# A change to a kernel

A Trainium2 kernel in raw Bass. Each change is traced through the code before it is run; then its result is given, and at the end why.

## The inputs

The reference program's inputs, by name, type and shape:

~~~text
x: float32 [4, 1024, 256]
cond_1024: float32 [4, 256]
ctx_1024: float32 [4, 77, 256]
mask_BxS2_bf1: bool [4, 77]
mask_SxS_bk0: bool [1024, 1024]
L0_xcond_adaLN_W: float32 [256, 2304]
L0_xcond_adaLN_b: float32 [2304]
L0_xcond_norm1_w: float32 [256]
L0_xcond_qkv_W: float32 [256, 768]
L0_xcond_attn_out_W: float32 [256, 256]
L0_xcond_normc_w: float32 [256]
L0_xcond_cq_W: float32 [256, 256]
L0_xcond_ck_W: float32 [256, 256]
L0_xcond_cv_W: float32 [256, 256]
L0_xcond_co_W: float32 [256, 256]
L0_xcond_norm2_w: float32 [256]
L0_xcond_mlp_W1: float32 [256, 1024]
L0_xcond_mlp_b1: float32 [1024]
L0_xcond_mlp_W2: float32 [1024, 256]
L0_xcond_mlp_b2: float32 [256]
L1_xcond_ln_gamma: float32 [256]
L1_xcond_ln_beta: float32 [256]
L1_xcond_Wq: float32 [256, 256]
L1_xcond_Wk: float32 [256, 256]
L1_xcond_Wv: float32 [256, 256]
L1_xcond_router_W: float32 [768, 3]
L1_xcond_router_b: float32 [3]
L1_xcond_e_w1: float32 [3, 768, 512]
L1_xcond_e_b1: float32 [3, 512]
L1_xcond_e_w2: float32 [3, 512, 256]
L1_xcond_e_b2: float32 [3, 256]
L1_xcond_gate_w1: float32 [768, 256]
L1_xcond_gate_b1: float32 [256]
L1_xcond_gate_w2: float32 [256, 256]
L1_xcond_gate_b2: float32 [256]
L1_xcond_out_w: float32 [256, 256]
L1_xcond_out_b: float32 [256]
L2_xcond_W_mod: float32 [256, 1536]
L2_xcond_b_mod: float32 [1536]
L2_xcond_W_qkv: float32 [256, 768]
L2_xcond_b_qkv: float32 [768]
L2_xcond_W_proj: float32 [256, 256]
L2_xcond_b_proj: float32 [256]
L2_xcond_W_qc: float32 [256, 256]
L2_xcond_b_qc: float32 [256]
L2_xcond_W_kvc: float32 [256, 512]
L2_xcond_b_kvc: float32 [512]
L2_xcond_W_cproj: float32 [256, 256]
L2_xcond_b_cproj: float32 [256]
L2_xcond_W_mlp1: float32 [256, 1024]
L2_xcond_b_mlp1: float32 [1024]
L2_xcond_W_mlp2: float32 [1024, 256]
L2_xcond_b_mlp2: float32 [256]
L3_xcond_Wq: float32 [256, 256]
L3_xcond_bq: float32 [256]
L3_xcond_Wkv: float32 [256, 512]
L3_xcond_bkv: float32 [512]
L3_xcond_Wp: float32 [256, 256]
L3_xcond_bp: float32 [256]
L3_xcond_Wss_q: float32 [256, 512]
L3_xcond_bss_q: float32 [512]
L3_xcond_Wss_kv: float32 [256, 512]
L3_xcond_bss_kv: float32 [512]
~~~

## The kernel

This version passes the check below. Parts that the changes do not touch are left out, as marked.

~~~python
from contextlib import ExitStack
import numpy as np
import concourse.bass as bass
from concourse import mybir
F32 = mybir.dt.float32
BF16 = mybir.dt.bfloat16
FP8 = mybir.dt.float8e4
U8 = mybir.dt.uint8
ALU = mybir.AluOpType
ACT = mybir.ActivationFunctionType
AX = mybir.AxisListType
P = 128
NB, SEQ, D = 4, 1024, 256
NT = SEQ // P
KT = D // P
H, HD = 16, 16
HG = 4
NG = H // HG
HALF = 512
NH = SEQ // HALF
# ... lines 21 to 26 left out
ROPE_N = SEQ // 2
# ... lines 28 to 34 left out
LIVE = 2
LIVE_W = NT // LIVE
PACE, PACE_FEW = 0.84, 0.8
MASKED = -float(2 ** 100)
MOD0, MOD2, MODQ, MODK = 0, 9 * D, 15 * D, 17 * D
MODN = 19 * D
# ... lines 41 to 49 stand in the diff
        ctx.enter_context(nc.allow_non_contiguous_dma(reason="vectors by feature, a few hundred elements each"))
        def sb(name, shape, dt=F32):
            return ctx.enter_context(nc.sbuf_tensor(name, shape, dt))
        def sem(name):
            return ctx.enter_context(nc.semaphore(name))
        X = sb("x_tok", [P, NB * NT, D])
        XN = sb("xn_tok", [P, NT, D])
        XT = sb("x_T", [P, KT, SEQ])
        BIG = sb("big", [P, 16384])
        PR = sb("probs", [P, 2, HG, SEQ])
        V = sb("v_self", [P, NT, H, 32])
        W = sb("weights", [P, 4096])
        MM = sb("mask_T", [P, NT, SEQ], FP8)
        VG = sb("v_group", [P, NT, HG, 32])
        OT = sb("o_T", [P, SEQ])
# ... lines 65 to 69 left out
        ident = sb("ident", [P, P])
        identb = sb("ident_b", [P, P], BF16)
# ... lines 72 to 77 left out
        ST = sb("bn_stats", [P, NT, 6])
        MV = sb("mean_var", [P, NT, 2])
        RS = sb("rstd", [P, NT])
        MHALF = sb("minus_half", [P, NT])
        NMP = sb("max_halves", [P, HG, NT, NH])
# ... lines 83 to 87 left out
        condT = sb("cond_T", [P, KT, NB])
        csT = sb("silu_cond_T", [P, KT, NB])
        A1 = sb("l1_scores_w", [P, KT, NB, NC + E3])
        V1T = sb("l1_v_T", [P, KT, NB, NC])
        NMK = sb("ring_marks", [P, 2])
        AKV = sb("l3_kv_scale", [P, KT, NB])
# ... lines 94 to 100 stand in the diff
        bigb = BIG[:, :].bitcast(BF16)
        QS = bigb[:, 0:16384].rearrange("p (h n) -> p h n", h=H)
        KS = bigb[:, 16384:32768].rearrange("p (h n) -> p h n", h=H)
        HT = BIG[:, 0:8192].rearrange("p (m n) -> p m n", m=MT_)
# ... lines 105 to 119 left out
        xnf = XN[:, :, :].rearrange("p a b -> p (a b)")
        COS, SIN = xnf[:, 0:ROPE_N], xnf[:, ROPE_N:2 * ROPE_N]
# ... lines 122 to 129 left out
        CXT = xnf[:, 0:3 * KT * CTX].rearrange("p (v k n) -> p v k n", v=3, k=KT)
# ... lines 131 to 135 left out
        KCF = BIG[:, 0:3072].rearrange("p (l k b n) -> p l k b n", l=3, k=KT, b=NB)
        KCR = BIG[:, 3072:6144].rearrange("p (l k b n) -> p l k b n", l=3, k=KT, b=NB)
        KCP = BIG[:, 6144:10752].bitcast(BF16).rearrange("p (a l k b n) -> p a l k b n", a=3, l=3, k=KT, b=NB)
# ... lines 139 to 145 stand in the diff
        MRZ = NMT[0:NB, 0:64].bitcast(BF16)
        FEW_T, FEW_D, FEW_Q = NMP[:, 0], NMP[:, 1, :, 0], NMP[:, 2, 0, 0:1]
        FEW = NMP[0:1, 3, 0, 0:1].bitcast(mybir.dt.int32)
# ... lines 149 to 162 left out
        mmf = MM[:, :, :].rearrange("p a b -> p (a b)").bitcast(F32)
# ... lines 164 to 181 left out
        QKd = nc.dram_tensor("qk_parts", [3, 2 * D, SEQ], BF16, kind="Internal").ap()
        KCd = nc.dram_tensor("kc_parts", [3, 3, D, NB * P], BF16, kind="Internal").ap()
        VCd = nc.dram_tensor("vc_rows", [3, NB, P, H * 32], F32, kind="Internal").ap()
        MODd = nc.dram_tensor("mod_rows", [NB, MODN], F32, kind="Internal").ap()
        MKd = nc.dram_tensor("mask_rows", [2, NB, P], BF16, kind="Internal").ap()
# ... lines 187 to 193 stand in the diff
        qk_ps, qk_t, qk_f, qk_h, qk_r, qk_m, qk_l, qk_out, cq_out = sems("qk_", "ps products full high rest middle low out cross_out")
        cs_in, krow_in, cst_a, cst_b = sems("", "cos_sin_in const_rows_in cross_stack0_in cross_stack1_in")
        stack_in = [sem(f"stack_in{g}") for g in range(NG)]
        v_ps, v_sb, vg_in, ring_full, ring_free = sems("", "v_ps v_rows v_group_in ring_full ring_free")
        nm_done, nmt_sb, nm_p1, nm_p2, nm_p3, nm_p4, nm_in = sems("nm_", "done turned high rest middle low in")
        st_full, ex_done, pv_done, acc_out, rec_done, at_done = sems("", "scores_T_full exp_done pv_done acc_out recip_done att_rows")
        c_full, c_free, c_nmT, c_nmt, c_p1, c_p2, c_p3, c_p4, c_nm_in = sems("c_", "max_full max_free nm_turned nm_sb nm_high nm_rest nm_middle nm_low nm_in")
        c_st, c_ex, c_pv, c_acc, c_tp, c_rec, c_at, kc_in = sems("c_", "scores_full exp_done pv_done acc_out turned recip att_rows kc_in")
        o_tp, o_xt_a, o_xt_d, o_ps, o_done = sems("o_", "turned xT_act xT_dve ps added")
        gate_in, bias_in, wg_done, bg_done, biased = sems("", "gate_in bias_in w_gated bias_gated biased")
        mg_in, mw_in, m_ps, m_h, m_ops, m_done, m_w2g, m_bg, m_biased = sems("m_", "gate_in w_in ps hidden out_ps added w2_gated bias_gated biased")
        v_zero, v_one, few_own = sems("", "v_zeroed v_ones few_differences")
        (e_v1b, e_ve, e_vesb, e_sc, e_mx, e_mxs, e_rl, e_px, e_sr, e_pxn, e_pt, e_ptsb, e_rt, e_r1, e_r2, e_r3, e_rex, e_r4, e_r5, e_rp, e_rpt, e_rptsb, e_hps, e_hsb, e_ops,
         e_ho, e_rot, e_rx_a, e_rx_d, e_fin, e_tg, e_yg, e_fd, e_pro, e_prd) = sems(
            "e_", "v_batch ve_ps ve_sb scores max max_scaled logits exp recip probs_n turned turned_sb router r_sum r_max r_shift r_exp r_den r_recip r_probs r_turned r_turned_sb "
# ... lines 209 to 224 stand in the diff
            return ap.rearrange("(c p) -> p c", p=P)
        def rowsview(ap):
            return ap.rearrange("(k p) m -> p k m", p=P)
# ... lines 228 to 232 left out
        def norm(l, b, i):
            return {0: 3 * b, 1: b + 12, 2: 3 * b + 16, 3: b + 28}[l] + i
# ... lines 235 to 238 left out
        def outs(l, b, i):
            return {0: 2 * b, 2: 2 * b + 8, 3: b + 16}[l] + i
# ... lines 241 to 248 left out
        def biases(l, b, i):
            return {2: 2 * b, 3: b + 8}[l] + i
        def key_tiles(few):
            return list(range(NT - LIVE, NT)) if few else list(range(NT))
# ... lines 253 to 258 left out
        def ring_order(few, with_max, with_tail):
            units = max_uses(few) if with_max else []
            at = min(len(units), 3 if few else 8)
            return units[:at] + ([("tail",)] if with_tail else []) + units[at:] + ([("nm",)] if with_max else [])
# ... lines 263 to 293 left out
                return s * RINGN + PRO
            return s * RINGN + PRO + (BODY - 2) + (g - 1) * BODY
        @block.sync
# ... lines 297 to 302 stand in the diff
            sp.dma_start(MWB[:, :, MODK:MODN], rowsview(io[L3 + "Wss_kv"])).then_inc(modw_in, 16)
            for a, z, n in ((MOD0, MOD2, L0 + "adaLN_b"), (MOD2, MODQ, L2 + "b_mod"), (MODQ, MODK, L3 + "bss_q"), (MODK, MODN, L3 + "bss_kv")):
                sp.dma_start(MBIAS[:, a:z], bcast(io[n], NB)).then_inc(modw_in, 16)
# ... lines 306 to 314 left out
            sp.dma_start(MRU, io["cross_mask"]).then_inc(maskrow_in, 16)
# ... lines 316 to 323 left out
            for b in range(NB):
                sp.dma_start(X[:, b * NT:(b + 1) * NT, :], io["x"][b].rearrange("(t p) d -> p t d", p=P)).then_inc(x_in, 16)
# ... lines 326 to 328 left out
            sp.wait_ge(dve_prep, at(DVE_PREP, "mod_b"))
            sp.dma_start(MODd, MROW).then_inc(mod_out, 16)
            sp.wait_ge(dve_prep, at(DVE_PREP, "kc_parts"))
            for a in range(3):
                for l in range(3):
                    sp.dma_start(KCd[a, l].rearrange("(k p) n -> p k n", p=P), KCP[:, a, l].rearrange("p k b n -> p k (b n)")).then_inc(kc_out, 16)
            for l in range(3):
                sp.wait_ge(dve_prep, at(DVE_PREP, f"vc_{l}"))
                sp.dma_start(VCd[l].rearrange("b p n -> p b n"), VCS.rearrange("p b h d -> p b (h d)")).then_inc(vc_out, 16)
# ... lines 338 to 347 stand in the diff
            sp.wait_ge(mrow_out, 2 * 16)
            sp.wait_ge(pe_prep, len(PE_PREP))
            sp.wait_ge(dve_prep, len(DVE_PREP))
            def load_gate(l, b, chunk, dst, done):
                base = {0: MOD0, 2: MOD2}[l]
                sp.dma_start(dst[:, :], MODd[bass.ds(b, 1), base + chunk * D:base + (chunk + 1) * D].broadcast_to([P, D])).then_inc(done, 16)
            def self_dma(l, b):
                s, n = selfs(l, b), norm(l, b, 0)
# ... lines 356 to 380 left out
            def cross_dma(l, b):
                c, n = crosses(l, b), norm(l, b, 0 if l == 3 else 1)
# ... lines 383 to 389 left out
                for r in range(6):
                    sp.dma_start(KC[r * HD:(r + 1) * HD, :, :], KCd[K_PARTS[r], li][:, bass.ts(b, P)].rearrange("(h d) n -> d h n", d=HD)).then_inc(kc_in, 16)
                sp.dma_start(KC[MASK_ROW:MASK_ROW + 1, :, :], MKd[0 if l == 0 else 1, bass.ds(b, 1), :].rearrange("a (c n) -> a c n", c=1).broadcast_to([1, H, P])).then_inc(kc_in, 16)
                sp.dma_start(KC[MAX_ROW:ROWS, :, :], io["k_rows"][1:4, 0:H * P].rearrange("r (h n) -> r h n", h=H)).then_inc(kc_in, 16)
                sp.dma_start(VC[:, :, :], VCd[li, bass.ds(b, 1)].rearrange("a p (h d) -> p (a h) d", h=H)).then_inc(kc_in, 16)
# ... lines 395 to 438 left out
            with sp.Fori(0, NB) as b:
                cross_dma(3, b)
                sp.wait_ge(o_done, outs(3, b, 0) * 4 + 4)
                sp.dma_start(io["y"][bass.ds(b, 1)].rearrange("a (t p) d -> p (a t) d", p=P), X[:, bass.ts(b, NT), :]).then_inc(y_out, 16)
            sp.wait_ge(y_out, 16 * NB)
        @block.tensor
        def _(pe):
            def mm(out, lhsT, rhs, first=True, last=True):
                return pe.matmul(out, lhsT, rhs, start=first, stop=last)
            pe.wait_ge(cond_in, 16)
            pe.wait_ge(const_in, 16)
# ... lines 450 to 455 stand in the diff
            for i in range(10):
                if i == 5:
                    pe.wait_ge(dve_prep, at(DVE_PREP, "mod_a"))
                lo, hi = mod_chunks[i]
                for kt in range(KT):
                    last = mm(PS[0:NB, 1 + i % 5, 0:hi - lo], (condT if hi <= MOD2 else csT)[:, kt, :], MWB[:, kt, lo:hi], kt == 0, kt == 1)
                if i in (4, 9):
                    last.then_inc(pe_prep, 1)
            pe.wait_ge(dve_prep, at(DVE_PREP, "mod_b"))
            for c in range(MODN // P):
                last = pe.transpose(PS[:, 0, c * NB:(c + 1) * NB], MROW[:, c * P:(c + 1) * P], ident[0:NB, 0:NB])
            last.then_inc(pe_prep, 1)
            pe.wait_ge(dve_prep, at(DVE_PREP, "ctx_rows"))
            for v in range(3):
                for kt in range(KT):
                    for b in range(NB):
                        last = pe.transpose(PS[:, 1 + v * KT + kt, b * NC:(b + 1) * NC], CTK[:, v, b, kt * P:(kt + 1) * P], ident[0:NC, 0:NC])
            last.then_inc(pe_prep, 1)
            pe.wait_ge(dve_prep, at(DVE_PREP, "ctx_T"))
            for l in range(3):
                for m in range(KT):
                    for kt in range(KT):
                        last = mm(PS[:, 1 + l * KT + m, 0:CTX], KCW[:, l, kt, m * P:(m + 1) * P], CXT[:, l, kt, :], kt == 0, kt == 1)
            last.then_inc(pe_prep, 1)
            pe.wait_ge(dve_prep, at(DVE_PREP, "kc"))
            pe.wait_ge(l1w_in, 7 * 16)
            for i, w in enumerate((W1K, W1V)):
                for m in range(KT):
                    for kt in range(KT):
                        last = mm(PS[:, 1 + i * KT + m, 0:CTX], w[:, kt, m * P:(m + 1) * P], CXT[:, 0, kt, :], kt == 0, kt == 1)
            last.then_inc(pe_prep, 1)
            for m in range(KT):
                for kt in range(KT):
                    last = pe.transpose(PS[:, 5, (m * KT + kt) * P:(m * KT + kt + 1) * P], W1Q[:, kt, m * P:(m + 1) * P], ident[:, :])
            last.then_inc(pe_prep, 1)
            pe.wait_ge(dve_prep, at(DVE_PREP, "wq_T"))
            for m in range(KT):
                for kt in range(KT):
                    last = mm(PS[:, 6 + m, 0:CTX], W1QT[:, kt, m * P:(m + 1) * P], K1T[:, kt, :], kt == 0, kt == 1)
            last.then_inc(pe_prep, 1)
            pe.wait_ge(dve_prep, at(DVE_PREP, "l1_kv"))
            for l in range(3):
                if l:
                    pe.wait_ge(dve_prep, at(DVE_PREP, f"vc_{l - 1}"))
                for b in range(NB):
# ... lines 501 to 514 stand in the diff
                    pe.wait_ge(ln_norm, n * 8 + t + 1)
                    for ft in range(KT):
                        last = pe.transpose(PS[:, ft * 2 + t // 4, (t % 4) * P:(t % 4 + 1) * P], XN[:, t, ft * P:(ft + 1) * P], ident[:, :])
                    if t % 4 == 3:
                        last.then_inc(ln_tp, 1)
            def project_pe(n, tiles, free, f0):
                for i, (w, col, rot) in enumerate(tiles):
                    for hf in range(NH):
# ... lines 523 to 529 left out
                        for kt in range(KT):
                            last = mm(PS[:, bank, :], w[:, kt, col:col + P], XT[:, kt, hf * HALF:(hf + 1) * HALF], kt == 0, kt == 1)
                        if rot is not None:
                            for kt in range(KT):
                                last = mm(PS[:, bank + 1, :], Wrot[:, kt, rot:rot + P], XT[:, kt, hf * HALF:(hf + 1) * HALF], kt == 0, kt == 1)
                        last.then_inc(qk_ps, 1)
            def self_pe(l, b):
                s, n = selfs(l, b), norm(l, b, 0)
                tiles = [(Wqkv, m * P + a * D, (m * P + a * D) if l == 0 else None) for m in range(KT) for a in range(2)]
                project_pe(n, tiles, qk_t if l == 0 else qk_f, 8 * b if l == 0 else qsteps(l, b, 0))
                for t in range(NT):
                    for kt in range(KT):
                        last = mm(PS[:, t // 2, (t % 2) * D:(t % 2 + 1) * D], XT[:, kt, t * P:(t + 1) * P], Wqkv[:, kt, 2 * D:3 * D], kt == 0, kt == 1)
# ... lines 543 to 553 left out
            def attend_pe(l, s, few):
# ... lines 555 to 566 left out
                def ring_op(op, ring, g):
# ... lines 568 to 570 left out
                    elif op[0] == "nm":
                        pe.wait_ge(nm_done, s * NG + g + 1)
                        pe.transpose(PS[0:HG * NT, 0, 0:P], NMG[:, :], ident[:, :]).then_inc(ring_full, 2)
# ... lines 574 to 660 left out
            def cross_pe(l, b):
# ... lines 662 to 675 left out
                pe.transpose(PS[:, 0, 0:P], NM[:, :, :].rearrange("p h t -> p (h t)"), ident[:, :]).then_inc(c_nmT, 1)
# ... lines 677 to 734 left out
            pe.wait_ge(pool_prep, POOL_WROT)
# ... lines 736 to 749 left out
            def layer1_pe(b):
# ... lines 751 to 777 left out
                def hidden(q, w, col):
# ... lines 779 to 783 left out
                    mm(PS[:, 4 + q % 4, :], VE[:, col:col + P], PT[0:NC, hf * HALF:(hf + 1) * HALF], False, True).then_inc(e_hps, 1)
# ... lines 785 to 815 left out
                for i in range(4):
# ... lines 817 to 821 left out
                    for t in (2 * i, 2 * i + 1):
                        c0 = (t % 2) * D
                        for kt in range(KT):
                            mm(PS[:, 4 + (i % 2) * 2, c0:c0 + D], XT[:, kt, t * P:(t + 1) * P], OW[:, kt, :], kt == 0, False)
                        mm(PS[:, 4 + (i % 2) * 2, c0:c0 + D], PTR[:, t * P:(t + 1) * P], B2O, False, True)
                        for kt in range(KT):
                            mm(PS[:, 5 + (i % 2) * 2, c0:c0 + D], GT[:, kt, t * P:(t + 1) * P], GW2[:, kt, :], kt == 0, False)
                        last = mm(PS[:, 5 + (i % 2) * 2, c0:c0 + D], ONE, GB2, False, True)
# ... lines 830 to 836 left out
            with pe.Fori(0, NB) as b:
                norm_pe(norm(3, b, 0))
# ... lines 839 to 841 left out
        def _(dve):
            def step(ins, name):
                ins.then_inc(dve_prep, 1)
                assert done.append(name) is None and DVE_PREP[len(done) - 1] == name, name
            def wait(name):
                dve.wait_ge(dve_prep, at(DVE_PREP, name))
            done = []
            dve.memset(CRS[:, :, :], 0.0)
            dve.memset(MRZ, 0.0)
# ... lines 851 to 856 stand in the diff
                    dve.wait_ge(pe_prep, at(PE_PREP, "mod_a" if i == 0 else "mod_b"))
                last = dve.tensor_tensor(MROW[:, lo:hi], PS[0:NB, 1 + i % 5, 0:hi - lo], MBIAS[:, lo:hi], ALU.add)
                if i in (4, 9):
                    step(last, "mod_a" if i == 4 else "mod_b")
            dve.wait_ge(pe_prep, at(PE_PREP, "mod_T"))
            step(dve.tensor_copy(MODC[:, :, :], PS[:, 0, 0:MODN // P * NB].rearrange("p (c b) -> p c b", b=NB)), "mod_T")
            dve.wait_ge(small_in, 15 * 16)
            wait("mod_T")
            for n, scale, shift in ((0, MOD0 + D, MOD0), (1, MOD0 + 4 * D, MOD0 + 3 * D), (2, MOD0 + 7 * D, MOD0 + 6 * D), (3, None, None),
                                    (4, MOD2 + D, MOD2), (5, None, None), (6, MOD2 + 4 * D, MOD2 + 3 * D), (7, MODQ, MODQ + D)):
                for kt in range(KT):
                    A, B = AB[:, n, kt, 0, :], AB[:, n, kt, 1, :]
                    if n < 3:
                        dve.tensor_scalar(A, MODC[:, scale // P + kt, :], 1.0, LNW[:, n, kt:kt + 1], ALU.add, ALU.mult)
                    elif n == 3:
                        dve.tensor_scalar(A, MODC[:, 0, :], 0.0, LNW[:, 3, kt:kt + 1], ALU.mult, ALU.add)
                    elif n == 5:
                        dve.memset(A, 1.0)
                    else:
                        dve.tensor_scalar(A, MODC[:, scale // P + kt, :], 1.0, None, ALU.add)
                    if n == 3:
                        last = dve.tensor_scalar(B, MODC[:, 0, :], 0.0, LNW[:, 4, kt:kt + 1], ALU.mult, ALU.add)
# ... lines 879 to 882 left out
            step(last, "ab")
            dve.wait_ge(ctx_in, 5 * 16)
            for b in range(NB):
                last = dve.bn_stats(CST[:, b, :], CTK[:, 0, b, :])
            step(last, "ctx_stats")
            wait("ctx_stats")
# ... lines 889 to 892 left out
            dve.wait_ge(pool_prep, POOL_CTX)
# ... lines 894 to 897 left out
            dve.wait_ge(pe_prep, at(PE_PREP, "ctx_T"))
# ... lines 899 to 905 left out
            dve.wait_ge(pe_prep, at(PE_PREP, "kc"))
            dve.wait_ge(pool_prep, POOL_ZERO)
# ... lines 908 to 915 left out
            wait("kc")
            full, rest = BIG[:, 0:3072], BIG[:, 3072:6144]
            part = [BIG[:, 6144 + a * 1536:6144 + (a + 1) * 1536].bitcast(BF16) for a in range(3)]
            step(dve.tensor_copy(part[0], full), "kc_high")
            wait("kc_high")
            step(dve.tensor_tensor(rest, full, part[0], ALU.subtract), "kc_rest")
            wait("kc_rest")
            step(dve.tensor_copy(part[1], rest), "kc_middle")
            wait("kc_middle")
            step(dve.tensor_tensor(part[2], rest, part[1], ALU.subtract), "kc_parts")
            dve.wait_ge(pe_prep, at(PE_PREP, "l1_kv"))
# ... lines 927 to 929 left out
            step(last, "l1_kv")
            dve.wait_ge(pe_prep, at(PE_PREP, "wq_T"))
            step(dve.tensor_copy(W1QT.rearrange("p k m -> p (k m)"), PS[:, 5, :]), "wq_T")
            dve.wait_ge(pe_prep, at(PE_PREP, "l1_a"))
            for m in range(KT):
                last = dve.tensor_copy(A1[:, m, :, 0:NC], PS[:, 6 + m, 0:CTX].rearrange("p (b n) -> p b n", b=NB))
            step(last, "l1_a")
            for l in range(3):
                dve.wait_ge(pe_prep, at(PE_PREP, f"vc_{l}"))
                if l:
                    dve.wait_ge(vc_out, l * 16)
                for b in range(NB):
# ... lines 942 to 944 left out
                    else:
                        last = dve.tensor_tensor(VCS[0:NC, b, :, 0:HD], src, (BV, BV3)[l - 1][0:NC, :].rearrange("p (h d) -> p h d", h=H), ALU.add)
                step(last, f"vc_{l}")
            dve.wait_ge(maskrow_in, 16)
            dve.memset(MRF[:, NC:P], 0.0)
            step(dve.tensor_copy(MRF[:, 0:NC], MRU), "mask_row_f")
# ... lines 951 to 987 stand in the diff
                    last = dve.bn_aggr(MV[:, t, :], ST[:, t, :])
                last.then_inc(ln_mv, 1)
                dve.wait_ge(ln_rs, n + 1)
                for t in range(NT):
                    dve.tensor_scalar(XN[:, t, :], x[:, t, :], MV[:, t, 0:1], RS[:, t:t + 1], ALU.subtract, ALU.mult).then_inc(ln_norm, 1)
                for hf in range(NH):
                    dve.wait_ge(ln_tp, n * 2 + hf + 1)
                    dve.tensor_scalar(XT[:, 1, hf * HALF:(hf + 1) * HALF], PS[:, 2 + hf, :], AB[:, ln, 1, 0, bass.ds(b, 1)], AB[:, ln, 1, 1, bass.ds(b, 1)],
                                      ALU.mult, ALU.add).then_inc(ln_xt_d, 1)
            def parts_dve(q0, st, steps):
                if 1 <= st <= steps:
# ... lines 999 to 1002 left out
                    dve.tensor_tensor(RR[:, k % 2, :], FR[:, k % 2, :], QKP[:, 0, k // 2, (k % 2) * HALF:(k % 2 + 1) * HALF], ALU.subtract).then_inc(qk_r, 1)
                if 2 <= st <= steps + 1:
                    k = st - 2
                    dve.wait_ge(qk_m, q0 + k + 1)
                    dve.tensor_tensor(QKP[:, 2, k // 2, (k % 2) * HALF:(k % 2 + 1) * HALF], RR[:, k % 2, :], QKP[:, 1, k // 2, (k % 2) * HALF:(k % 2 + 1) * HALF],
                                      ALU.subtract).then_inc(qk_l, 1)
            def self_dve(l, b):
# ... lines 1010 to 1012 left out
                for st in range(10):
                    if l == 0 and st < 8:
# ... lines 1015 to 1018 left out
                        dve.tensor_tensor(T12[:, 0, :], PS[:, bank, :], COS, ALU.mult)
                        dve.tensor_tensor(T12[:, 1, :], PS[:, bank + 1, :], SIN, ALU.mult).then_inc(qk_t, 1)
                        dve.wait_ge(qk_t, b * 8 + st + 1)
                        dve.tensor_tensor(FR[:, st % 2, :], T12[:, 0, :], T12[:, 1, :], ALU.add).then_inc(qk_f, 1)
# ... lines 1023 to 1039 left out
            def attend_dve(s, few):
                def ring_op(op, ring, g):
                    if op[0] == "max":
# ... lines 1043 to 1047 left out
                        else:
                            last = dve.tensor_reduce(NMP[:, j, qt, hf:hf + 1], PS[:, ring.bank(), :], AX.X, ALU.max, negate=True)
# ... lines 1050 to 1058 left out
                    else:
# ... lines 1060 to 1064 left out
                        for t in range(NT):
                            src = PS[:, t // 4, :].rearrange("p (t j m) -> p t j m", t=4, j=HG)
                            last = dve.tensor_tensor(XN[:, t, bass.ts(g, HG * HD)].rearrange("p (j d) -> p j d", j=HG), src[:, t % 4, :, 0:HD],
                                                     REC[:, t, :].rearrange("p (j a) -> p j a", a=1).broadcast_to([P, HG, HD]), ALU.mult)
# ... lines 1069 to 1078 left out
                for op in max_uses(few) + [("nm",)]:
                    ring_op(op, ring, 0)
                run(0, True, False)
                with dve.Fori(1, NG - 1) as g:
# ... lines 1083 to 1089 stand in the diff
                    dve.tensor_copy(XT[:, 1, hf * HALF:(hf + 1) * HALF], PS[:, 2 + hf, :]).then_inc(o_xt_d, 1)
                if biased_i is not None:
                    dve.wait_ge(biased, biased_i + 1)
                for k in range(4):
# ... lines 1094 to 1099 stand in the diff
                    parts_dve(q0, st, 4)
                for r in range(32):
                    g, qt = r // 8, r % 8
                    dve.wait_ge(c_full, c * 32 + r + 1)
                    dve.tensor_reduce(NM[:, g * HG:(g + 1) * HG, qt], PS[:, r % 2, 0:HG * NC].rearrange("p (j n) -> p j n", j=HG), AX.X, ALU.max, negate=True).then_inc(c_free, 1)
                dve.wait_ge(c_nmT, c + 1)
                dve.tensor_copy(NMT[:, :], PS[:, 0, 0:P]).then_inc(c_nmt, 1)
                for g in range(NG):
# ... lines 1108 to 1116 left out
                    for t in range(NT):
                        src = PS[:, t // 4, :].rearrange("p (t j m) -> p t j m", t=4, j=HG)
                        last = dve.tensor_tensor(XN[:, t, g * HG * HD:(g + 1) * HG * HD].rearrange("p (j d) -> p j d", j=HG), src[:, t % 4, :, 0:HD],
                                                 REC[:, t, :].rearrange("p (j a) -> p j a", a=1).broadcast_to([P, HG, HD]), ALU.mult)
                        if t % 4 == 3:
                            last.then_inc(c_at, 1)
            def mlp_dve(l, b):
                m_ = mlps(l, b)
                dve.wait_ge(m_biased, m_ + 1)
                for k in range(4):
                    dve.wait_ge(m_ops, m_ * 4 + k + 1)
                    x = X[:, bass.ds(b * NT + 2 * k, 2), :].rearrange("p a d -> p (a d)")
                    dve.tensor_tensor(x, PS[:, k, :], x, ALU.add).then_inc(m_done, 1)
            def layer02_dve(l, b, x_sem, x_val):
# ... lines 1131 to 1140 stand in the diff
                layer02_dve(0, b, x_in, NB * 16)
            dve.wait_ge(w_in[1], (E3 * 5 + 8) * 16)
            dve.memset(ONE, 1.0).then_inc(e_prd, 1)
            dve.wait_ge(e_pro, 1)
            dve.tensor_tensor(ANC, PS[:, 4, 0:14 * NB].rearrange("p (m b) -> p m b", m=14), ANB.rearrange("p (m a) -> p m a", a=1).broadcast_to([P, 14, NB]), ALU.add).then_inc(e_prd, 1)
            dve.tensor_tensor(RAC, PS[:, 5, 0:16].rearrange("p (b e) -> p b e", e=4)[:, :, 0:E3], RB.rearrange("p (a e) -> p a e", a=1).broadcast_to([P, NB, E3]), ALU.add).then_inc(e_prd, 1)
            dve.tensor_tensor(B2O, PS[0:E3, 6, 0:D], OBB, ALU.add).then_inc(e_prd, 1)
            dve.wait_ge(e_prd, 4)
            def layer1_dve(b):
                n = norm(1, b, 0)
                dve.tensor_copy(V1B, V1T[:, :, bass.ds(b, 1), :].rearrange("p k a n -> p k (a n)")).then_inc(e_v1b, 1)
                norm_dve(n, b, 3, m_done, 4 * NB)
                dve.wait_ge(e_sc, b + 1)
                for i in range(2):
                    ps = PS[:, i, 0:320].rearrange("p (t n) -> p t n", n=80)
                    dve.tensor_tensor(RL[:, i * 4:(i + 1) * 4, :], ps[:, :, NC:NC + E3], RAC[:, bass.ds(b, 1), :].broadcast_to([P, 4, E3]), ALU.add).then_inc(e_rl, 1)
                    dve.tensor_reduce(NX1[:, i * 4:(i + 1) * 4], ps[:, :, 0:NC], AX.X, ALU.max, negate=True).then_inc(e_mx, 1)
                dve.wait_ge(e_mx, b * 2 + 2)
                dve.tensor_scalar(SR1, NX1, SCALE1, None, ALU.mult).then_inc(e_mxs, 1)
# ... lines 1160 to 1162 left out
                dve.tensor_tensor(PX[:, :, 0:NC], PX[:, :, 0:NC], NX1.rearrange("p (t a) -> p t a", a=1).broadcast_to([P, NT, NC]), ALU.mult).then_inc(e_pxn, 1)
                dve.wait_ge(e_rt, b + 1)
                dve.wait_ge(e_rl, b * 2 + 2)
                dve.tensor_tensor(RL, PS[:, 0, 0:NT * 4].rearrange("p (t e) -> p t e", e=4)[:, :, 0:E3], RL, ALU.add).then_inc(e_r1, 1)
                dve.wait_ge(e_r1, b + 1)
                dve.tensor_reduce(RM, RL, AX.X, ALU.max, negate=True).then_inc(e_r2, 1)
                dve.wait_ge(e_r2, b + 1)
                bc = RM.rearrange("p (t a) -> p t a", a=1).broadcast_to([P, NT, E3])
                dve.tensor_tensor(RL, RL, bc, ALU.add).then_inc(e_r3, 1)
                dve.wait_ge(e_rex, b + 1)
                dve.tensor_reduce(RM, RP, AX.X, ALU.add).then_inc(e_r4, 1)
# ... lines 1174 to 1176 left out
                dve.tensor_tensor(RP, RP, SX1.rearrange("p (t a) -> p t a", a=1).broadcast_to([P, NT, E3]), ALU.mult).then_inc(e_rp, 1)
                dve.wait_ge(e_rpt, b + 1)
                dve.tensor_copy(PTR.rearrange("p (a n) -> p a n", a=2), PS[0:E3, 0:2, :]).then_inc(e_rptsb, 1)
                for e in range(E3):
                    for t in range(NT):
                        o = e * NT + t
                        dve.wait_ge(e_ops, b * 24 + o + 1)
                        if e == 0:
                            dve.tensor_scalar(ROU[:, t, :], PS[:, o % 4, 0:D], RP[:, t, 0:1], None, ALU.mult).then_inc(e_ho, 1)
                        else:
                            dve.wait_ge(e_ho, b * 24 + o - NT + 1)
                            dve.scalar_tensor_tensor(ROU[:, t, :], PS[:, o % 4, 0:D], RP[:, t, e:e + 1], ROU[:, t, :], ALU.mult, ALU.add).then_inc(e_ho, 1)
                for hf in range(NH):
                    dve.wait_ge(e_rot, b * 2 + hf + 1)
                    dve.tensor_copy(XT[:, 1, hf * HALF:(hf + 1) * HALF], PS[:, 2 + hf, :]).then_inc(e_rx_d, 1)
                for i in range(4):
# ... lines 1193 to 1195 left out
                    dve.scalar_tensor_tensor(YG[:, i % 2, :], TG[:, i % 2, :], 1.0, PS[:, 4 + (i % 2) * 2, :], ALU.add, ALU.mult).then_inc(e_yg, 1)
                    dve.wait_ge(e_yg, b * 4 + i + 1)
                    x = X[:, bass.ds(b * NT + 2 * i, 2), :].rearrange("p a d -> p (a d)")
                    dve.scalar_tensor_tensor(x, YG[:, i % 2, :], 0.5, x, ALU.mult, ALU.add).then_inc(e_fd, 1)
# ... lines 1200 to 1203 left out
            dve.memset(V[:, :, :, HD:HD + 1], 1.0).then_inc(v_one, 1)
            with dve.Fori(0, NB) as b:
                layer02_dve(2, b, e_fd, 4 * NB)
# ... lines 1207 to 1213 stand in the diff
                return act.activation(out, in_, ACT.Copy)
            act.wait_ge(dve_prep, at(DVE_PREP, "cond_T"))
            act.activation(csT[:, :, :], condT[:, :, :], ACT.Silu).then_inc(act_prep, 1)
            def norm_act(n, b, ln):
                for hf in range(NH):
                    act.wait_ge(ln_tp, n * 2 + hf + 1)
                    settle(act)
                    act.activation(XT[:, 0, hf * HALF:(hf + 1) * HALF], PS[:, hf, :], ACT.Identity, bias=AB[:, ln, 0, 1, bass.ds(b, 1)],
                                   scale=AB[:, ln, 0, 0, bass.ds(b, 1)]).then_inc(ln_xt_a, 1)
            def parts_act(q0, steps, bias):
                for st in range(steps + 1):
                    if st < steps:
                        k = st
                        if bias is None:
# ... lines 1228 to 1234 left out
                        copy(QKP[:, 0, k // 2, (k % 2) * HALF:(k % 2 + 1) * HALF], FR[:, k % 2, :]).then_inc(qk_h, 1)
                    if st >= 1:
                        k = st - 1
                        act.wait_ge(qk_r, q0 + k + 1)
                        copy(QKP[:, 1, k // 2, (k % 2) * HALF:(k % 2 + 1) * HALF], RR[:, k % 2, :]).then_inc(qk_m, 1)
# ... lines 1240 to 1268 left out
            def out_act(l, b, i):
                o = outs(l, b, i)
                for hf in range(NH):
                    act.wait_ge(o_tp, o * 2 + hf + 1)
                    copy(XT[:, 0, hf * HALF:(hf + 1) * HALF], PS[:, hf, :]).then_inc(o_xt_a, 1)
# ... lines 1274 to 1282 left out
            def mlp_act(l, b):
                m_ = mlps(l, b)
                for i in range(MT_ * NH):
                    m, hf = i // 2, i % 2
                    act.wait_ge(m_ps, m_ * 16 + i + 1)
                    act.activation(HT[:, m, hf * HALF:(hf + 1) * HALF], PS[:, 4 + i % 4, :], ACT.Gelu_apprx_tanh, bias=B1[:, 0 if l == 0 else 1, m:m + 1]).then_inc(m_h, 1)
# ... lines 1289 to 1297 left out
            act.wait_ge(dve_prep, len(DVE_PREP))
# ... lines 1299 to 1302 left out
            def layer1_act(b):
# ... lines 1304 to 1316 left out
                for q in range(28):
# ... lines 1318 to 1325 left out
                    act.activation(dst, PS[:, 4 + q % 4, :], ACT.Silu, bias=ANC[:, m, bass.ds(b, 1)]).then_inc(e_hsb, 1)
                for hf in range(NH):
                    act.wait_ge(e_rot, b * 2 + hf + 1)
                    copy(XT[:, 0, hf * HALF:(hf + 1) * HALF], PS[:, hf, :]).then_inc(e_rx_a, 1)
# ... lines 1330 to 1344 left out
        def _(pool):
            pool.wait_ge(const_in, 16)
            pool.tensor_copy(identb[:, :], ident[:, :])
            pool.tensor_scalar(bigI[:, :], ident[:, :], MASKED, 0.0, ALU.mult, ALU.add).then_inc(pool_prep, 1)
            pool.wait_ge(dve_prep, at(DVE_PREP, "mod_T"))
            pool.tensor_scalar(AKV[:, :, :], MODC[:, MODK // P:MODK // P + KT, :], 1.0, 0.0, ALU.add, ALU.add).then_inc(pool_prep, 1)
# ... lines 1351 to 1356 left out
            last.then_inc(pool_prep, 1)
            pool.wait_ge(pool_go, 1)
            for v, eps in enumerate((1e-6, 1e-5)):
                pool.tensor_scalar(CRS[:, v, :], CMV[:, :, 1], eps, 0.0, ALU.add, ALU.add).then_inc(pool_prep, 1)
            pool.wait_ge(pool_prep, 5)
            for v in range(2):
                pool.tensor_tensor(CRS[:, v, :], CRS[:, v, :], MHALF[0:NC, 0:NB], ALU.pow).then_inc(pool_prep, 1)
            pool.wait_ge(dve_prep, at(DVE_PREP, "mod_b"))
            pool.memset(BIG[:, 0:3072], 0.0)
            pool.memset(VCS, 0.0).then_inc(pool_prep, 1)
            pool.wait_ge(pool_prep, 8)
            pool.memset(VCS[0:NC, :, :, HD:HD + 1], 1.0).then_inc(pool_prep, 1)
            pool.wait_ge(pe_prep, at(PE_PREP, "ctx_T"))
            pool.memset(V[:, :, :, :], 0.0).then_inc(v_zero, 1)
            def norm_pool(n, ln):
                pool.wait_ge(ln_mv, n + 1)
                settle(pool)
                pool.tensor_scalar(NHLF[:, :], MV[:, :, 1], LN_EPS[ln], 0.0, ALU.add, ALU.add).then_inc(ln_ep, 1)
                pool.wait_ge(ln_ep, n + 1)
                settle(pool)
                pool.tensor_tensor(RS[:, :], NHLF[:, :], MHALF[:, :], ALU.pow).then_inc(ln_rs, 1)
            def add_bias(b, n, bias, done):
# ... lines 1379 to 1381 left out
                pool.tensor_tensor(x, x, bias[:, :].rearrange("p (a d) -> p a d", a=1).broadcast_to([P, NT, D]), ALU.add).then_inc(done, 1)
            def gate_weights(gi, w):
                pool.wait_ge(gate_in, (gi + 1) * 16)
                settle(pool)
                pool.tensor_tensor(WG[:, :, :], w, GATE[:, :].rearrange("p (a d) -> p a d", a=1).broadcast_to([P, KT, D]), ALU.mult).then_inc(wg_done, 1)
            def max_parts(src, rows, waits, base, first, p1, p2, p3, p4):
                pool.wait_ge(first, base + 1)
# ... lines 1389 to 1392 left out
                pool.tensor_tensor(NMR[0:rows, :], src[0:rows, :], NMB[0:rows, 0, :], ALU.subtract).then_inc(p2, 1)
# ... lines 1394 to 1398 left out
                pool.tensor_tensor(NMB[0:rows, 2, :], NMR[0:rows, :], NMB[0:rows, 1, :], ALU.subtract).then_inc(p4, 1)
            def self_pool(l, b):
                s, n = selfs(l, b), norm(l, b, 0)
                gate_weights(gates(l, b, 0), Wo)
                if l == 2:
                    pool.wait_ge(bias_in, (biases(l, b, 0) + 1) * 16)
                    settle(pool)
                    pool.tensor_tensor(BIASB[:, :], BIASB[:, :], GATE[:, :], ALU.mult).then_inc(bg_done, 1)
                    pool.wait_ge(bg_done, b + 1)
                    add_bias(b, n, BIASB, biased)
                def group(g, peeled0=False):
# ... lines 1410 to 1414 left out
                    pool.tensor_copy(VG[:, :, :, :].rearrange("p t j d -> p t (j d)"), V[:, :, bass.ds(g * HG, HG), :].rearrange("p t j d -> p t (j d)")).then_inc(vg_in, 1)
# ... lines 1416 to 1431 left out
            def mlp_pool(l, b):
# ... lines 1433 to 1435 left out
                pool.tensor_tensor(BIASM[:, :], BIASM[:, :], GATEM[:, :], ALU.mult).then_inc(m_bg, 1)
                pool.wait_ge(mw_in, (m_ + 1) * 32)
                settle(pool)
                pool.tensor_tensor(W2, W2, GATEM[:, :].rearrange("p (a d) -> p a d", a=1).broadcast_to([P, MT_, D]), ALU.mult).then_inc(m_w2g, 1)
# ... lines 1440 to 1448 left out
            pool.wait_ge(dve_prep, len(DVE_PREP))
# ... lines 1450 to 1485 left out
    io = {n: nc.dram_tensor(f"in_{n}", a.shape, mybir.dt.from_np(a.dtype), kind="ExternalInput").ap() for n, a in arrays.items()}
# ... lines 1487 to 1490 left out
~~~

## The check

Each version is built for the chip and then run in the instruction-level simulator with its race detector on. The run must end, and the outputs must be finite and agree with the reference within bounds. A version can fail by a data race, a semaphore race, a deadlock, NaN or inf, wrong values, a read of memory that it has not written, or a refusal by the build. The simulator fills memory that was never written with NaN and refuses most reads of bytes that still belong to an earlier tile.

## Change 1, to the kernel above

~~~diff
--- before.py
+++ after.py
@@ -41,9 +41,10 @@
 LN_EPS = [1e-5, 1e-5, 1e-5, 1e-5, 1e-6, 1e-6, 1e-6, 1e-5]
 POOL_IDENT, POOL_AKV, POOL_WROT, POOL_CTX, POOL_ZERO = 1, 2, 3, 7, 9
 MASK_TILES = [f"mask_{t}" for t in range(NT)]
-PE_PREP = ["cond_T", "mod_a", "mod_b", "mod_T", "ctx_T", "kc", "l1_kv", "wq_T", "l1_a", "vc_0", "vc_1", "vc_2"] + MASK_TILES + ["few_sum"]
-DVE_PREP = ["zeros", "cond_T", "mod_a", "mod_b", "mod_T", "ab", "ctx_stats", "ctx_rows", "ctx_T", "kc", "kc_high", "kc_rest", "kc_middle", "kc_parts",
-            "l1_kv", "wq_T", "l1_a", "vc_0", "vc_1", "vc_2", "mask_row_f", "mask_row"] + [m for t in range(NT) for m in (f"mask_bf_{t}", f"mask_{t}")] + ["few_rows", "few", "v_ones"]
+PE_PREP = ["cond_T"] + MASK_TILES + ["few_sum", "mod_a", "mod_b", "mod_T", "ctx_T", "kc", "l1_kv", "wq_T", "l1_a", "vc_0", "vc_1", "vc_2"]
+DVE_PREP = (["zeros", "cond_T"] + [m for t in range(NT) for m in (f"mask_bf_{t}", f"mask_{t}")]
+            + ["few_rows", "few", "mod_a", "mod_b", "mod_T", "ab", "ctx_stats", "ctx_rows", "ctx_T", "kc", "kc_high", "kc_rest", "kc_middle", "kc_parts",
+               "l1_kv", "wq_T", "l1_a", "vc_0", "vc_1", "vc_2", "mask_row_f", "mask_row", "v_ones"])
 def pixart_kernel(nc, io):
     ctx = ExitStack()
     with ctx:
@@ -94,7 +95,7 @@
         NMG = sb("group_max", [P, HG * NT])
         CST = sb("ctx_stats", [NC, NB, 6])
         CMV = sb("ctx_mean_var", [NC, NB, 2])
-        MARK = sb("settled", [1, 136], BF16)
+        MARK = sb("settled", [P, 136], BF16)
         CRS = sb("ctx_rstd", [NC, 2, NB])
         PS = ctx.enter_context(nc.psum_tensor("ps", [P, 8, HALF], F32))
         PSB = PS[:, :, :].bitcast(BF16)
@@ -139,7 +140,7 @@
         VCS = BIG[:, 10752:12800].rearrange("p (b h d) -> p b h d", b=NB, h=H)
         K1T = OT[:, 0:KT * CTX].rearrange("p (k n) -> p k n", k=KT)
         MKB = WG[:, :, :].rearrange("p a b -> p (a b)").bitcast(BF16)[:, 0:SEQ]
-        MKU = VG[:, :, :, :].rearrange("p a b c -> p (a b c)").bitcast(U8)[:, 0:SEQ]
+        MKU = xnf.bitcast(U8).rearrange("p (t n) -> p t n", t=NT)
         MRU = GATE[0:NB, 0:32].bitcast(U8)[:, 0:NC]
         MRF = BIASB[0:NB, 0:P]
         MRB = NMR[0:NB, 0:64].bitcast(BF16)
@@ -187,7 +188,8 @@
         def sems(prefix, names):
             return [sem(prefix + n) for n in names.split()]
         x_in, cond_in, modw_in, ctx_in, l1w_in, const_in, small_in = sems("", "x_in cond_in mod_w_in ctx_in l1_w_in const_in small_in")
-        mask_in, maskrow_in, kc_out, vc_out, mod_out, mrow_out = sems("", "mask_in mask_row_in kc_out vc_out mod_out mask_row_out")
+        mask_in = sems("mask_in_", "first second")
+        maskrow_in, kc_out, vc_out, mod_out, mrow_out = sems("", "mask_row_in kc_out vc_out mod_out mask_row_out")
         pe_prep, dve_prep, pool_prep, act_prep, pool_go = sems("", "pe_prep dve_prep pool_prep act_prep ctx_mean_var")
         w_in = [sem(f"w_in{l}") for l in range(4)]
         ln_st, ln_mv, ln_ep, ln_rs, ln_norm, ln_tp, ln_xt_a, ln_xt_d = sems("ln_", "stats mean_var eps rstd rows turned xT_act xT_dve")
@@ -209,16 +211,17 @@
             "hidden_ps hidden out_ps mixed mix_turned mixT_act mixT_dve fin_ps tanh gated added anchors_ps anchors")
         y_out = sem("y_out")
         mod_chunks = [(a, min(a + HALF, z)) for lo, z in ((MOD0, MOD2), (MOD2, MODQ), (MODQ, MODK), (MODK, MODN)) for a in range(lo, z, HALF)]
-        places = []
+        places = [0, 0, 0]
         def settle(eng):
-            places.append(eng)
-            own = MARK[:, len(places) - 1:len(places)]
+            e = 2 if eng is nc.scalar else 1 if eng is nc.vector else 0
+            own, one = MARK[32 * e:32 * e + 1, places[e]:places[e] + 1], ident[32 * e:32 * e + 1, 0:1]
+            places[e] += 1
             if eng is nc.scalar:
-                eng.activation(own, ident[0:1, 0:1], ACT.Copy)
+                eng.activation(own, one, ACT.Copy)
             elif eng is nc.vector:
                 eng.memset(own, 0.0)
             else:
-                eng.tensor_tensor(own, ident[0:1, 0:1], ident[0:1, 0:1], ALU.add)
+                eng.tensor_tensor(own, one, one, ALU.add)
         def at(names, name):
             return names.index(name) + 1
         def colview(ap):
@@ -297,6 +300,8 @@
         def _(sp):
             sp.dma_start(condR, io["cond_1024"]).then_inc(cond_in, 16)
             sp.dma_start(ident[:, :], io["ident"]).then_inc(const_in, 16)
+            for t in range(0, NT, 4):
+                sp.dma_start(MKU[:, t:t + 4, :], io["self_mask"][t * P:(t + 4) * P, :].rearrange("(t p) k -> p t k", p=P)).then_inc(mask_in[t // 4], 16)
             sp.dma_start(MWB[:, :, MOD0:MOD2], rowsview(io[L0 + "adaLN_W"])).then_inc(modw_in, 16)
             sp.dma_start(MWB[:, :, MOD2:MODQ], rowsview(io[L2 + "W_mod"])).then_inc(modw_in, 16)
             sp.dma_start(MWB[:, :, MODQ:MODK], rowsview(io[L3 + "Wss_q"])).then_inc(modw_in, 16)
@@ -338,10 +343,6 @@
             sp.wait_ge(dve_prep, at(DVE_PREP, "mask_row"))
             sp.dma_start(MKd[0], MRB).then_inc(mrow_out, 16)
             sp.dma_start(MKd[1], MRZ).then_inc(mrow_out, 16)
-            for t in range(NT):
-                if t:
-                    sp.wait_ge(dve_prep, at(DVE_PREP, f"mask_bf_{t - 1}"))
-                sp.dma_start(MKU, io["self_mask"][t * P:(t + 1) * P, :]).then_inc(mask_in, 16)
             sp.wait_ge(mod_out, 16)
             sp.wait_ge(kc_out, 9 * 16)
             sp.wait_ge(vc_out, 3 * 16)
@@ -450,6 +451,15 @@
             for kt in range(KT):
                 last = pe.transpose(PS[:, 0, kt * NB:(kt + 1) * NB], condR[:, kt * P:(kt + 1) * P], ident[0:NB, 0:NB])
             last.then_inc(pe_prep, 1)
+            for t in range(NT):
+                pe.wait_ge(dve_prep, at(DVE_PREP, f"mask_bf_{t}"))
+                if t == 0:
+                    pe.wait_ge(pool_prep, POOL_IDENT)
+                for k in range(NT):
+                    last = pe.transpose(PSB[:, 4 + (t % 2) * 2 + k // 4, (k % 4) * P:(k % 4 + 1) * P], MKB[:, k * P:(k + 1) * P], identb[:, :])
+                last.then_inc(pe_prep, 1)
+            pe.wait_ge(dve_prep, at(DVE_PREP, "few_rows"))
+            mm(PS[0:1, 7, 0:1], FEW_Q, MHALF[:, 0:1]).then_inc(pe_prep, 1)
             pe.wait_ge(modw_in, 8 * 16)
             pe.wait_ge(dve_prep, at(DVE_PREP, "cond_T"))
             pe.wait_ge(act_prep, 1)
@@ -501,14 +511,6 @@
                     for kt in range(KT):
                         last = mm(PS[0:NC, 1 + b // 2, (b % 2) * D:(b % 2 + 1) * D], CXT[:, l, kt, b * NC:(b + 1) * NC], KCW[:, l, kt, D:2 * D], kt == 0, kt == 1)
                 last.then_inc(pe_prep, 1)
-            for t in range(NT):
-                pe.wait_ge(dve_prep, at(DVE_PREP, f"mask_bf_{t}"))
-                for k in range(NT):
-                    last = pe.transpose(PSB[:, 4 + (t % 2) * 2 + k // 4, (k % 4) * P:(k % 4 + 1) * P], MKB[:, k * P:(k + 1) * P], identb[:, :])
-                last.then_inc(pe_prep, 1)
-            pe.wait_ge(dve_prep, at(DVE_PREP, "few_rows"))
-            mm(PS[0:1, 0, 0:1], FEW_Q, MHALF[:, 0:1]).then_inc(pe_prep, 1)
-            pe.wait_ge(dve_prep, at(DVE_PREP, "few"))
             few_pe = pe.value_load(FEW)
             def norm_pe(n):
                 for t in range(NT):
@@ -851,6 +853,25 @@
             step(dve.memset(MHALF[:, :], -0.5), "zeros")
             dve.wait_ge(pe_prep, at(PE_PREP, "cond_T"))
             step(dve.tensor_copy(condT[:, :, :], PS[:, 0, 0:KT * NB].rearrange("p (k b) -> p k b", k=KT)), "cond_T")
+            for t in range(NT):
+                dve.wait_ge(mask_in[t // 4], 16)
+                if t:
+                    dve.wait_ge(pe_prep, at(PE_PREP, f"mask_{t - 1}"))
+                    wait(f"mask_{t - 1}")
+                step(dve.tensor_scalar(MKB, MKU[:, t, :], -1.0, 1.0, ALU.mult, ALU.add), f"mask_bf_{t}")
+                wait(f"mask_bf_{t}")
+                dve.tensor_reduce(FEW_T[:, t, 0:1], MKB[:, 0:(NT - LIVE) * P], AX.X, ALU.min)
+                dve.tensor_reduce(FEW_T[:, t, 1:2], MKB[:, (NT - LIVE) * P:], AX.X, ALU.min)
+                dve.wait_ge(pe_prep, at(PE_PREP, f"mask_{t}"))
+                for i in range(2):
+                    last = dve.tensor_copy(MM[:, i * 4:(i + 1) * 4, t * P:(t + 1) * P], PSB[:, 4 + (t % 2) * 2 + i, 0:HALF].rearrange("p (k q) -> p k q", q=P), saturate=False)
+                step(last, f"mask_{t}")
+            wait(f"mask_{NT - 1}")
+            dve.tensor_tensor(FEW_D, FEW_T[:, :, 0], FEW_T[:, :, 1], ALU.subtract).then_inc(few_own, 1)
+            dve.wait_ge(few_own, 1)
+            step(dve.tensor_reduce(FEW_Q, FEW_D, AX.X, ALU.min), "few_rows")
+            dve.wait_ge(pe_prep, at(PE_PREP, "few_sum"))
+            step(dve.tensor_scalar(FEW, PS[0:1, 7, 0:1], -2.0, 1.0 - P, ALU.mult, ALU.add), "few")
             dve.wait_ge(modw_in, 8 * 16)
             for i, (lo, hi) in enumerate(mod_chunks):
                 if i in (0, 5):
@@ -951,37 +972,18 @@
             wait("mask_row_f")
             dve.tensor_scalar(MRB, MRF, 1.0, -MASKED, ALU.subtract, ALU.mult)
             step(dve.memset(MRZ[:, NC:P], MASKED), "mask_row")
-            for t in range(NT):
-                dve.wait_ge(mask_in, (t + 1) * 16)
-                if t:
-                    dve.wait_ge(pe_prep, at(PE_PREP, f"mask_{t - 1}"))
-                    wait(f"mask_{t - 1}")
-                step(dve.tensor_scalar(MKB, MKU, -1.0, 1.0, ALU.mult, ALU.add), f"mask_bf_{t}")
-                wait(f"mask_bf_{t}")
-                dve.tensor_reduce(FEW_T[:, t, 0:1], MKB[:, 0:(NT - LIVE) * P], AX.X, ALU.min)
-                dve.tensor_reduce(FEW_T[:, t, 1:2], MKB[:, (NT - LIVE) * P:], AX.X, ALU.min)
-                dve.wait_ge(pe_prep, at(PE_PREP, f"mask_{t}"))
-                for i in range(2):
-                    last = dve.tensor_copy(MM[:, i * 4:(i + 1) * 4, t * P:(t + 1) * P], PSB[:, 4 + (t % 2) * 2 + i, 0:HALF].rearrange("p (k q) -> p k q", q=P), saturate=False)
-                step(last, f"mask_{t}")
-            wait(f"mask_{NT - 1}")
-            dve.tensor_tensor(FEW_D, FEW_T[:, :, 0], FEW_T[:, :, 1], ALU.subtract).then_inc(few_own, 1)
-            dve.wait_ge(few_own, 1)
-            step(dve.tensor_reduce(FEW_Q, FEW_D, AX.X, ALU.min), "few_rows")
-            dve.wait_ge(pe_prep, at(PE_PREP, "few_sum"))
-            step(dve.tensor_scalar(FEW, PS[0:1, 0, 0:1], -2.0, 1.0 - P, ALU.mult, ALU.add), "few")
-            wait("few")
-            few_dve = dve.value_load(FEW)
             dve.wait_ge(v_zero, 1)
             step(dve.memset(V[:, :, :, HD:HD + 1], 1.0), "v_ones")
             assert len(done) == len(DVE_PREP)
+            few_dve = dve.value_load(FEW)
             def norm_dve(n, b, ln, x_sem, x_val):
-                dve.wait_ge(x_sem, x_val)
-                settle(dve)
                 x = X[:, bass.ts(b, NT), :]
-                for t in range(NT):
-                    last = dve.bn_stats(ST[:, t, :], x[:, t, :])
-                last.then_inc(ln_st, 1)
+                if x_sem is not None:
+                    dve.wait_ge(x_sem, x_val)
+                    settle(dve)
+                    for t in range(NT):
+                        last = dve.bn_stats(ST[:, t, :], x[:, t, :])
+                    last.then_inc(ln_st, 1)
                 dve.wait_ge(ln_st, n + 1)
                 settle(dve)
                 for t in range(NT):
@@ -1083,7 +1085,7 @@
                     run(g, True, True)
                 run(NG - 1, False, True)
                 ring_op(("tail",), Ring(ring_at(s, NG - 1) + 2, few), NG - 1)
-            def out_dve(l, b, i, biased_i):
+            def out_dve(l, b, i, biased_i, stats=True):
                 o = outs(l, b, i)
                 for hf in range(NH):
                     dve.wait_ge(o_tp, o * 2 + hf + 1)
@@ -1094,6 +1096,16 @@
                     dve.wait_ge(o_ps, o * 4 + k + 1)
                     x = X[:, bass.ds(b * NT + 2 * k, 2), :].rearrange("p a d -> p (a d)")
                     dve.tensor_tensor(x, PS[:, 4 + k, :], x, ALU.add).then_inc(o_done, 1)
+                    if stats and k:
+                        pair_stats(o, b, k - 1)
+                if stats:
+                    pair_stats(o, b, 3).then_inc(ln_st, 1)
+            def pair_stats(o, b, k):
+                dve.wait_ge(o_done, o * 4 + k + 1)
+                settle(dve)
+                for t in (2 * k, 2 * k + 1):
+                    last = dve.bn_stats(ST[:, t, :], X[:, bass.ds(b * NT + t, 1), :].rearrange("p a d -> p (a d)"))
+                return last
             def cross_dve(l, b):
                 c, q0 = crosses(l, b), qsteps(l, b, 0 if l == 3 else 1)
                 for st in range(6):
@@ -1131,10 +1143,10 @@
                 norm_dve(norm(l, b, 0), b, 0 if l == 0 else 4, x_sem, x_val)
                 self_dve(l, b)
                 out_dve(l, b, 0, biases(l, b, 0) if l == 2 else None)
-                norm_dve(norm(l, b, 1), b, 1 if l == 0 else 5, o_done, outs(l, b, 0) * 4 + 4)
+                norm_dve(norm(l, b, 1), b, 1 if l == 0 else 5, None, None)
                 cross_dve(l, b)
                 out_dve(l, b, 1, biases(l, b, 1) if l == 2 else None)
-                norm_dve(norm(l, b, 2), b, 2 if l == 0 else 6, o_done, outs(l, b, 1) * 4 + 4)
+                norm_dve(norm(l, b, 2), b, 2 if l == 0 else 6, None, None)
                 mlp_dve(l, b)
             dve.wait_ge(dve_prep, len(DVE_PREP))
             with dve.Fori(0, NB) as b:
@@ -1207,7 +1219,7 @@
             with dve.Fori(0, NB) as b:
                 norm_dve(norm(3, b, 0), b, 7, m_done, 8 * NB)
                 cross_dve(3, b)
-                out_dve(3, b, 0, biases(3, b, 0))
+                out_dve(3, b, 0, biases(3, b, 0), stats=False)
         @block.scalar
         def _(act):
             def copy(out, in_):
~~~

### Trace

1. Hunks in the diff's order.
- `PE_PREP` and `DVE_PREP` move the mask names and `few_*` near the front; `v_ones` stays last.
- `MARK` becomes [P, 136] bf16.
- `MKU` moves from `VG` to all of `xnf`, seen as u8 [P, 8, 1024].
- `mask_in` becomes two semaphores.
- `settle` gets one partition (0, 32, 64) and one column counter per engine.
- SP: two mask DMAs early, eight late ones removed.
- PE: mask transposes (banks 4 to 7) and the few-sum matmul (bank 7) go before the mod chunks; the wait for `few` is removed.
- DVE: the mask block moves after `cond_T`; `few_dve` is loaded after `v_ones`.
- `norm_dve` may skip its statistics; `out_dve` gains `pair_stats`, writing `ST` and incrementing `ln_st`; layer 3 passes `stats=False`.

2. Do the name lists match the order of increments? PE issues cond_T, mask_0 to mask_7, few_sum, mod_a, mod_b, mod_T and so on, which is the new list. DVE issues zeros, cond_T, then mask_bf_t and mask_t, few_rows, few, mod_a, and so on to mask_row, v_ones. `assert ... DVE_PREP[len(done) - 1] == name` holds for each. The totals remain 21 for PE and 41 for DVE. ACT's `at(DVE_PREP, "cond_T")` is still 2.

3. Do the new DMAs fit? `xnf` is 8*256 floats, 8192 bytes per partition; 8*1024 u8 is 8192. DMA 0 fills t = 0..3 from rows 0 to 511 as [128, 4, 1024], DMA 1 fills t = 4..7. Each has its own semaphore, and `dve.wait_ge(mask_in[t // 4], 16)` wants the full 16 of one DMA: t = 0 and 3 use the first, t = 4 and 7 the second. Two DMAs in flight sharing a count would be the hazard the Trainium skill describes under DMA semaphores; here each owns its count.

4. Who else writes `xnf` early? `CXT` is written for `ctx_T`, after DVE has read all mask tiles and passed `wait(f"mask_{NT - 1}")`. `COS` and `SIN` also lie there; their load is not printed, but SP's per-layer code comes after `sp.wait_ge(dve_prep, len(DVE_PREP))`. The aliases in lines 105 to 119 and 122 to 129 are left out, so a further early user of `xnf` cannot be excluded by a printed line.

5. `MKB` lies on `WG` and the result on `MM`, both written earlier than before. `gate_weights` writes `WG` after prep. `mmf` is a float view of `MM`, and lines 164 to 181 are left out. Could a prep buffer on `mmf` be loaded over the mask? Layer 1's weights or preparation scratch would do so if placed there. No printed line puts anything there, so this stays an open risk, not a finding.

6. Mask loop, t = 0. DVE writes `MKB`, increments mask_bf_0 (3). PE waits 3 and `POOL_IDENT`, which Pool gives after `const_in` only, so no cycle; `identb` is written before that increment by each core. PE transposes into banks 4 and 5. DVE reduces into `FEW_T[:, 0]`, waits for PE mask_0 (2), copies to `MM`, increments mask_0 (4). t = 1: DVE waits PE mask_0 and own mask_0 before overwriting `MKB`, so PE's reads are done; banks 6 and 7. t = 2: PE waits mask_bf_2, which follows the wait on mask_1, so banks 4 and 5 were read out. t = 7 uses banks 6 and 7.

7. few: DVE waits mask_7, subtracts, waits `few_own`, and reduces to `FEW_Q`. PE waits few_rows, after the copy from bank 7, and writes `PS[0:1, 7, 0:1]`. `MHALF` comes from step zeros. DVE waits few_sum and reads bank 7. Meanwhile PE may start mod chunk 0 in bank 1, later banks 2 to 5: is one of these still being read? Banks 4 and 5 were last read at mask_6, below few_rows. Bank 7 next gets l1_a, after waits on much later DVE steps. No bank is shared by two engines at once.

8. Removed waits. PE's `value_load(FEW)` has no wait for `few`. In the vc loop with l = 2 PE waits at `vc_1`, far past `few` in `DVE_PREP`. DVE's load lacks `wait("few")`, and the DRAIN does not make a same-engine read safe; but DVE has since executed `wait("mod_T")` and `wait("mask_row_f")`, both counts above `few`. In the printed lines nothing writes `NMP[0:1, 3, 0, 0:1]` between; attention's `NMP` writes come later.

9. Does moving the mask ahead leave a wait circular? DVE's mask needs SP's DMAs, issued ahead of every SP wait printed. PE's mod chunks need `modw_in` and `act_prep`; ACT needs only cond_T. Pool waits for mod_T, which needs PE and DVE. `v_ones` needs `v_zero`, from Pool after ctx_T. All proceed.

10. `settle`: does a column overflow 136? The old total over all engines fitted, or the old slice would fail. DVE gains 4 per statistics-bearing `out_dve`, traced 4 times, and loses 4 from the skipped branches, 12 net, but no longer shares columns. Partition starts 0, 32, 64 are legal, operands stay [1, 1], and `ident` is loaded on all partitions. The bytes per partition of `MARK` are unchanged, because fewer partitions reserve the same bytes. Input and output start in the same quadrant.

11. `pair_stats`, l = 0, b = 0, i = 0, o = 0. k = 0: add to tiles 0 and 1, o_done 1. k = 1: add to tiles 2 and 3, then `wait_ge(o_done, 1)`, statistics of 0 and 1. k = 3: statistics of 4 and 5 after o_done 3. The tail waits 4 and does 6 and 7, incrementing `ln_st`. For b = 3, i = 1, o = 7, the last wait is 32, the old value of `outs*4 + 4`. These tiles are disjoint from the one just being added.

12. `ln_st` count: norm 0 increments in `norm_dve`, norms 1 and 2 in the two `out_dve` calls: three per b, matching `3 * b + i`. Layer 1 (12 + b) passes `m_done`. Layer 2 repeats at 16 + 3b. Layer 3 (28 + b) passes `m_done` and `stats=False`, so no extra increment. `ST` is overwritten only after the previous aggregate: `ln_rs` was waited for since, and Pool needs `ln_mv` for it.

13. Could Pool's bias add touch `X` during the earlier statistics? Its waits are in left-out lines 1379 to 1381. Before layer 2's adds DVE waits on `biased`, so that add is complete. The next one takes a norm index; `norm_dve` still reads X after the statistics, so any wait on that norm's rows covers them too.

14. Weighing: the counts, banks and removed waits all close. The riskiest new access is the early use of `xnf` for `MKU`, closed against `CXT` by `wait(f"mask_{NT - 1}")`; the early fill of `MM` against unseen `mmf` views is the residual risk, and would show as a race or wrong values. The forecast is that the version will pass.

Verdict before the run: it passes the check (chance of passing: 77 in 100).

### Result

The version passed the check.

## Why change 1 passed

A near version failed with a data race:

~~~text
RaceCondition: Serialization hazard (Pool instruction with Q7 core 0 reading SBUF partitions 64-79 then Pool instruction with Q7 core 4 reading SBUF partitions 64-79): the earlier instruction is Pool instruction #21 and engine Pool is only synchronized with Pool instructions through #20 when the current instruction issues; two Q7 cores both reading, or both writing, the same 16 SBUF partitions at the same time can corrupt data and hang the Pool engine (seen on trn2 hardware). Make the Pool engine wait for the earlier instruction's completion before it issues the current one.
Earlier instruction:
[cut]
~~~

From that version to this one:

~~~diff
--- before.py
+++ after.py
@@ -214,5 +214,5 @@
         places = [0, 0, 0]
         def settle(eng):
-            e = 0 if eng is nc.scalar else 1 if eng is nc.vector else 2
+            e = 2 if eng is nc.scalar else 1 if eng is nc.vector else 0
             own, one = MARK[32 * e:32 * e + 1, places[e]:places[e] + 1], ident[32 * e:32 * e + 1, 0:1]
             places[e] += 1
~~~

The easiest place to break was which partition the Pool side of `settle` touches. Pool issues `settle(pool)` and then a full-width instruction with no wait between, for example `pool.tensor_scalar(NHLF[:, :], ...)` in `norm_pool`. A Pool instruction's Q7 cores are counted from the start partition of its operand.

With `e = 2 if eng is nc.scalar else 1 if eng is nc.vector else 0`, Pool's mark is `MARK[0:1, ...]` and `ident[0:1, 0:1]`. Core 0 serves it, and core 0 also serves partitions 0-15 of the next instruction, so one core takes both in its own order.

The near version gave Pool `e = 2`, hence partition 64. Core 0 then read partitions 64-79 for the mark, while core 4 read them for a following instruction that starts at partition 0. That is the pair in the message: "Q7 core 0 reading SBUF partitions 64-79 then Pool instruction with Q7 core 4". Pool was synchronized only through #20, not #21. #21 is likely a `settle` instruction; the message as cut does not name it.

The hazard rule comes from the message. The Trainium skill's GPSIMD page adds that consecutive Pool instructions are no barrier between cores. ACT at 64 and DVE at 32 have no Q7 cores. The kernel before the change used `ident[0:1, 0:1]` for Pool, which protected it too.

The trace in hindsight. The forecast was right. The pass rests on steps 2 to 12, where counts, banks and removed waits close, but the closest risk was left untested: step 10 accepts "Partition starts 0, 32, 64 are legal" without asking which engine gets which start, or which Q7 core serves it. Step 14 names `MKU` on `xnf` as the riskiest access instead. Steps 4, 5 and 13 leaned on left-out lines: other views of `xnf`, the `mmf` views, and Pool's waits in `add_bias`. The run settles those doubts for the simulator only; a chip was not run. The trace named no second fault.

To carry over. When a change moves a small Pool instruction to another start partition, count its Q7 cores from that start and compare with the unwaited Pool instructions beside it; two different cores both reading, or both writing, the same 16 partitions need a wait or an explicit drain between them.
